# A change to a kernel

A Trainium2 kernel in raw Bass. Each change is traced through the code before it is run; then its result is given, and at the end why.

## The inputs

From the reference program:

~~~python
kernel_name = 'mk_xattn_seq_d1_seqx_r2_432b35'
~~~

The reference program's inputs, by name, type and shape:

~~~text
x: float32 [16, 256, 512]
ctx_1024: float32 [16, 256, 512]
fside_BxSx2_0: float32 [16, 256, 2]
fside_BxS2x2_0: float32 [16, 256, 2]
mask_BxS2_bf1: bool [16, 256]
L0_xattn_q_norm_g: float32 [512]
L0_xattn_q_norm_b: float32 [512]
L0_xattn_kv_norm_g: float32 [512]
L0_xattn_kv_norm_b: float32 [512]
L0_xattn_in_proj_w: float32 [1536, 512]
L0_xattn_in_proj_b: float32 [1536]
L0_xattn_out_proj_w: float32 [512, 512]
L0_xattn_out_proj_b: float32 [512]
L0_xattn_spatial_scale: float32 [16]
L0_xattn_spatial_offset: float32 [16]
L0_xattn_mlp_norm_g: float32 [512]
L0_xattn_mlp_norm_b: float32 [512]
L0_xattn_mlp_w1: float32 [2048, 512]
L0_xattn_mlp_b1: float32 [2048]
L0_xattn_mlp_w2: float32 [512, 2048]
L0_xattn_mlp_b2: float32 [512]
~~~

## The kernel

This version passes the check below. Parts that the changes do not touch are left out, as marked.

~~~python
from contextlib import ExitStack
import concourse.bass as bass
from concourse import mybir
F32 = mybir.dt.float32
F32R = mybir.dt.float32r
BF16 = mybir.dt.bfloat16
F16 = mybir.dt.float16
U8 = mybir.dt.uint8
ALU = mybir.AluOpType
ACT = mybir.ActivationFunctionType
P = 128
LN_EPS = 1e-05
P_SCALE = 2.0 ** 14
HI, LO = 0, 1
PASSES = ((HI, HI), (HI, LO), (LO, HI))
PV_PASSES = ((0, 0), (0, 1), (0, 2), (1, 0), (1, 1))
class Signal:
    def __init__(self, sem, step=1):
        self.sem, self.step, self.count = sem, step, 0
class Queue:
    def __init__(self):
        self.ops, self.seen = [], {}
    def wait(self, *marks):
        for mark in marks:
            if mark is None:
                continue
            signal, value = mark
            if self.seen.get(id(signal), 0) < value:
                self.seen[id(signal)] = value
                self.ops.append(lambda e, s=signal.sem, v=value: e.wait_ge(s, v))
    def do(self, make, signal=None):
        if signal is None:
            self.ops.append(make)
            return None
        signal.count += signal.step
        self.ops.append(lambda e, s=signal: make(e).then_inc(s.sem, s.step))
        return signal, signal.count
# ... lines 38 to 40 left out
def build_block(nc, x, ctx, tok_xy, q_xy, mask, w_qkv, w_o, w_1, w_2, cols, b_o, b_2, sp_scale, sp_offset, out, x1_dram):
    B, L, D = x.shape
    T = ctx.shape[1]
    H = sp_scale.shape[1]
    HD = D // H
    FF = w_1.shape[1]
    KT = D // P
    LC, TC = L // P, T // P
    HG, HPG = H // 4, 4
    MT = FF // P
    N_ITEMS = B * H
    GROUP_TOK = 512
    N_GROUPS = B * L // GROUP_TOK
    GT = GROUP_TOK // P
# ... lines 55 to 57 left out
    with es:
        ARENA = 16512
        top = [ARENA]
        def sb(name, shape, dt, at=None):
            size = mybir.dt.size(dt)
            for s in shape[1:]:
                size *= s
            off = top[0] if at is None else at
            if at is None:
                top[0] += (size + 31) // 32 * 32
                assert top[0] <= 229344, (name, top[0])
            return nc.alloc_sbuf_tensor_at(name, shape, dt, offset=off)
# ... lines 70 to 72 left out
        offset_sb = sb("offset", [P, H], F32)
        q_neg = sb("q_neg", [P, B * LC * 2], F32)
        gq = sb("gq", [P, KT], F32)
        bias_qkv = sb("bias_qkv", [P, 12], F32)
        bias_1 = sb("bias_1", [P, MT], F32)
        neg_half = sb("neg_half", [P, 4], F32)
        stats = sb("stats", [P, 4, 6], F32)
        mean_var = sb("mean_var", [P, 4, 2], F32)
# ... lines 81 to 96 stand in the diff
        x1_t = sb("x1_t", [P, 2, D], F32)
# ... lines 98 to 104 stand in the diff
        PT_RING = 6
        pT = sb("pT", [P, PT_RING, 2, TC * L], F16)
        top[0] = phase1
        w_1_sb = sb("w_1_sb", [P, 2, KT, FF], F32R)
        w_2_sb = sb("w_2_sb", [P, 2, MT, D], F32R)
        hT = sb("hT", [P, 2, 2, KT, GROUP_TOK], F32R)
        hid = sb("hid", [P, 3, 2, GROUP_TOK], F32R)
# ... lines 112 to 119 stand in the diff
        ps_s = [bank("ps_s0"), bank("ps_s1")]
        ps_pt = [bank("ps_pt0"), bank("ps_pt1")]
        ps_pv = bank("ps_pv")
        ps_tr = bank("ps_tr")
        ps_qk = bank("ps_qk")
        ps_vo = bank("ps_vo")
        def sig(name, step=1):
            return Signal(es.enter_context(nc.semaphore(name)), step)
        def dsig(name):
            return sig(name, 16)
        pe, act, dve, pool, sp = Queue(), Queue(), Queue(), Queue(), Queue()
        s_cols, s_small, s_bo = dsig("s_cols"), dsig("s_small"), dsig("s_bo")
        cols_in = sp.do(lambda e: e.dma_start(cols_sb[:], cols), s_cols)
        small_in = None
        for dst, src in ((scale_neg[:], sp_scale.to_broadcast([P, H])), (offset_sb[:], sp_offset.to_broadcast([P, H])),
                         (q_neg[:], q_xy)):
            small_in = sp.do(lambda e, d=dst, s=src: e.dma_start(d, s), s_small)
        G_Q, B_Q, G_KV, B_KV, B_IN, G_M, B_M, B_1 = 0, 4, 8, 12, 16, 28, 32, 36
        s_id, s_cst = sig("s_id"), sig("s_cst")
        pool.wait(pool.do(lambda e: e.memset(ident[:], 0.0), s_id))
# ... lines 140 to 146 stand in the diff
        dve.do(lambda e: e.tensor_scalar(scale_neg[:], scale_neg[:], -1.0, None, ALU.mult), s_cst)
        gq_done = dve.do(lambda e: e.tensor_scalar(gq[:], cols_sb[:, G_Q:G_Q + KT], SCORE_SCALE, None, ALU.mult), s_cst)
        consts_done = dve.do(lambda e: e.tensor_scalar(q_neg[:], q_neg[:], -1.0, None, ALU.mult), s_cst)
        s_w = [dsig("s_w0"), dsig("s_w1")]
        s_w_hi, s_w_lo, s_bmm, s_bcol = sig("s_w_hi"), sig("s_w_lo"), sig("s_bmm"), sig("s_bcol")
        stages = (raw[:], soft[:, 0:4, :, :].rearrange("p a b c -> p a (b c)"))
        w_lo_done = {}
# ... lines 154 to 158 left out
        for sec in range(4):
            stage = stages[sec % 2]
            src = w_o if sec == 3 else w_qkv[:, sec * D:(sec + 1) * D]
            sp.wait(w_lo_done.get(sec - 2), bmm_done if sec >= 2 else None)
            w_in = sp.do(lambda e, d=stage, s=src.rearrange("(k p) n -> p k n", p=P): e.dma_start(d, s), s_w[sec % 2])
            if sec < 3:
                b_ln = B_Q if sec == 0 else B_KV
                pe.wait(w_in, cols_in)
                for m in range(KT):
                    for k in range(KT):
                        mm = lambda e, m=m, k=k, sec=sec, st=stage, b=b_ln: e.matmul(
                            ps_tr[:, sec * KT + m:sec * KT + m + 1], st[:, k, m * P:(m + 1) * P],
                            cols_sb[:, b + k:b + k + 1], start=(k == 0), stop=(k == KT - 1))
                        last = pe.do(mm, s_bmm if (m, k) == (KT - 1, KT - 1) else None)
                bmm_done = last
            act.wait(w_in, gq_done)
            dve.wait(w_in)
            for k in range(KT):
                hi, lo = weight_parts(sec, k)
                g = {0: gq[:, k:k + 1], 3: 1.0}.get(sec, cols_sb[:, G_KV + k:G_KV + k + 1])
                hi_done = act.do(lambda e, o=hi, i=stage[:, k, :], g=g: e.activation(o, i, ACT.Copy, scale=g), s_w_hi)
                dve.wait(hi_done, gq_done)
# ... lines 181 to 187 stand in the diff
        s_raw = [dsig(f"s_raw{i}") for i in range(4)]
        s_st, s_ag, s_ve, s_rs, s_ap = sig("s_st"), sig("s_ag"), sig("s_ve"), sig("s_rs"), sig("s_ap")
# ... lines 190 to 201 stand in the diff
        def got(*key):
            if key not in done and (key[0] in FIRST_USE or any(i < 0 for i in key[1:])):
                return None
# ... lines 205 to 215 stand in the diff
                tok_rows[:], tok_xy[b:b + 1].to_broadcast([P, 2, T])), s_xy)
# ... lines 217 to 234 stand in the diff
            for k in range(KT):
                tr = lambda e, i=i, k=k: e.transpose(ps_tr[:, k * P:(k + 1) * P], raw[:, i, k * P:(k + 1) * P], ident[:])
                last = pe.do(tr, s_xtr if k == KT - 1 else None)
            done["xtr", b, i] = last
        def x_parts(b, i):
            ring, which, tok = b % 2, i // 2, (i % 2) * P
            src = ps_tr[:].rearrange("p (k t) -> p k t", k=KT)
            hi = xT[:, ring, which, HI, :, tok:tok + P]
            lo = xT[:, ring, which, LO, :, tok:tok + P]
            act.wait(got("xtr", b, i), got("qk", 4 * (b - 2) + 3, 1), got("vproj", b - 2, 1))
            hi_done = act.do(lambda e, o=hi, s=src: e.activation(o, s, ACT.Copy), s_xhi)
            dve.wait(hi_done)
            done["xlo", b, i] = done["xlo_last",] = dve.do(lambda e, o=lo, s=src, h=hi: e.tensor_tensor(
                o, s, h.bitcast(F32), ALU.subtract), s_xlo)
        def qk_steps(G, which):
            b, hg = divmod(G, HG)
            ring = b % 2
            steps = []
            for k in range(KT):
                for wp, xp in PASSES:
# ... lines 255 to 292 stand in the diff
            m1 = dve.do(lambda e: e.tensor_scalar(row, src, 0.0, -3.0e38, ALU.is_equal, ALU.mult), s_mrow)
            done["mrow_conv", b] = m1
            dve.wait(m1)
            done["mrow", b] = dve.do(lambda e: e.tensor_scalar(row, row, 3.0e38, None, ALU.mult), s_mrow)
        def v_steps(b, tt):
            ring = b % 2
            steps = []
            for k in range(KT):
                for xp, wp in PASSES:
                    first, last = (k, xp, wp) == (0, 0, 0), (k, xp, wp) == (KT - 1,) + PASSES[-1]
                    mm = lambda e, k=k, wp=wp, xp=xp, f=first, l=last: e.matmul(
                        ps_vo[:], xT[:, ring, 1, xp, k, tt * P:(tt + 1) * P], w_qkv_sb[:, wp, k, 2 * D:3 * D], start=f, stop=l)
                    def step(mm=mm, f=first, l=last):
                        if f:
                            pe.wait(got("xlo", b, 3), got("vo_free"), w_lo_done[2])
                        r = pe.do(mm, s_v if l else None)
                        if l:
                            done["vproj", b, tt] = r
                    steps.append(step)
            return steps
        def v_split(b, tt):
# ... lines 314 to 338 stand in the diff
            act.wait(got("d2max", b))
            done["dist", b] = act.do(lambda e: e.activation(d, d, ACT.Sqrt), s_dist)
        def bias_tile(i):
            b, h = divmod(i, H)
            pool.wait(got("dist", b), got("t", i - SOFT_RING), consts_done, *(stage_free if i < SOFT_RING else ()))
            done["bias", i] = pool.do(lambda e: e.tensor_scalar(
# ... lines 345 to 355 stand in the diff
            dve.wait(got("score", i), got("bias", i), got("exp", i - SOFT_RING))
            for lc in range(LC):
                done["max", i] = done["max", i, lc] = dve.do(lambda e, lc=lc: e.tensor_tensor_reduce(
                    soft[:, i % SOFT_RING, lc, :], ps_s[i % 2][:, lc * T:(lc + 1) * T], soft[:, i % SOFT_RING, lc, :], -1.0, 3.0e38,
                    ALU.add, ALU.min, neg_max[:, i % SOFT_RING, lc:lc + 1]), s_max)
        def exps(i):
            act.wait(got("inv", i - SOFT_RING))
            for lc in range(LC):
                act.wait(got("max", i, lc))
                done["exp", i] = act.do(lambda e, lc=lc: e.activation(
                    soft[:, i % SOFT_RING, lc, :], soft[:, i % SOFT_RING, lc, :], ACT.Exp, scale=-1.0, bias=neg_max[:, i % SOFT_RING, lc:lc + 1],
                    accum_out=row_sum[:, i % SOFT_RING, lc:lc + 1]), s_exp)
        def inverse(i):
            dve.wait(got("exp", i), got("norm", i - SOFT_RING))
            done["inv", i] = dve.do(lambda e: e.reciprocal(row_inv[:, i % SOFT_RING, :], row_sum[:, i % SOFT_RING, :]), s_inv)
        def normalise(i):
            pool.wait(got("inv", i))
            for lc in range(LC):
                done["norm", i] = pool.do(lambda e, lc=lc: e.tensor_scalar(
                    soft[:, i % SOFT_RING, lc, :], soft[:, i % SOFT_RING, lc, :], row_inv[:, i % SOFT_RING, lc:lc + 1], P_SCALE, ALU.mult, ALU.mult), s_norm)
        def p_transpose(i):
            pe.wait(got("norm", i), got("ptlo", i - 2))
            for tc in range(TC):
                for lc in range(LC):
                    tr = lambda e, tc=tc, lc=lc: e.transpose(
                        ps_pt[i % 2][:, tc * L + lc * P:tc * L + (lc + 1) * P], soft[:, i % SOFT_RING, lc, tc * P:(tc + 1) * P], ident[:])
                    r = pe.do(tr, s_t if (tc, lc) == (TC - 1, LC - 1) else None)
            done["t", i] = r
        def p_parts(i):
            hi, lo = pT[:, i % PT_RING, 0, :], pT[:, i % PT_RING, 1, :]
            act.wait(got("t", i), got("pv", (i - PT_RING) // 4) if i >= PT_RING else None)
            hi_done = act.do(lambda e: e.activation(hi, ps_pt[i % 2][:], ACT.Copy), s_pthi)
# ... lines 388 to 406 stand in the diff
            done["y", G] = dve.do(lambda e: e.tensor_scalar(
                attn_y[:], ps_pv[:, 0:L], 1.0 / P_SCALE, bias_qkv[:, 2 * KT + hg:2 * KT + hg + 1], ALU.mult, ALU.add), s_y)
        def attn_parts(G):
            b, hg = divmod(G, HG)
            hi, lo = attnT[:, b % 2, HI, hg, :], attnT[:, b % 2, LO, hg, :]
            act.wait(got("y", G), got("oproj", b - 2, 1))
            hi_done = act.do(lambda e: e.activation(hi, attn_y[:], ACT.Copy), s_ahi)
            pool.wait(hi_done)
            done["alo", G] = pool.do(lambda e: e.tensor_tensor(lo, attn_y[:], hi.bitcast(F32), ALU.subtract), s_alo)
        def o_steps(b, tt):
            steps = []
            for k in range(KT):
                for ap_, wp in PASSES:
                    first, last = (k, ap_, wp) == (0, 0, 0), (k, ap_, wp) == (KT - 1,) + PASSES[-1]
                    mm = lambda e, k=k, wp=wp, ap_=ap_, f=first, l=last: e.matmul(
                        ps_vo[:], attnT[:, b % 2, ap_, k, tt * P:(tt + 1) * P], w_o_sb[:, wp, k, :], start=f, stop=l)
                    def step(mm=mm, f=first, l=last):
                        if f:
                            pe.wait(got("alo", 4 * b + 3), got("vo_free"), w_lo_done[3])
                        r = pe.do(mm, s_o if l else None)
                        if l:
# ... lines 428 to 564 stand in the diff
        s_b2 = dsig("s_b2")
# ... lines 566 to 571 stand in the diff
        ps_acc = [ps_s[0], ps_s[1], ps_pt[0], ps_pt[1]]
        ps_m1 = [ps_pv, ps_qk]
        ps_b1 = ps_vo
# ... lines 575 to 580 stand in the diff
            sp.wait(got("w1lo", m - 4), got("b1m", m - 4), got("w2lo", m - 4))
            done["w1in", m] = sp.do(lambda e: e.dma_start(
                w_stage[:, r, :].rearrange("p (k n) -> p k n", k=KT),
                w_1[:, m * P:(m + 1) * P].rearrange("(k p) n -> p k n", p=P)), s_w1[r])
            done["w2in", m] = sp.do(lambda e: e.dma_start(w_stage[:, 4 + r, :], w_2[m * P:(m + 1) * P, :]), s_w2[r])
        def weight_tile(m):
            r = m % 4
            pe.wait(got("w1in", m), got("b1", m - 1))
            for k in range(KT):
                mm = lambda e, k=k: e.matmul(ps_b1[:, m:m + 1], w_stage[:, r, k * P:(k + 1) * P],
# ... lines 591 to 593 left out
            for k in range(KT):
                hi = w_1_sb[:, HI, k, m * P:(m + 1) * P]
# ... lines 596 to 603 left out
            done["b1", m] = dve.do(lambda e: e.tensor_tensor(bias_1[:, m:m + 1], ps_b1[:, m:m + 1],
                                                             cols_sb[:, B_1 + m:B_1 + m + 1], ALU.add), s_b1)
            pool.wait(w2hi)
            done["w2lo", m] = pool.do(lambda e: e.tensor_tensor(w_2_sb[:, LO, m, :], w_stage[:, 4 + r, :],
                                                                w_2_sb[:, HI, m, :].bitcast(F32), ALU.subtract), s_w2lo)
        def g_load(g):
# ... lines 610 to 617 stand in the diff
        def g_rstd(g):
            dve.wait(got("gag", g))
            ve = dve.do(lambda e: e.tensor_scalar(var_eps[:], mean_var[:, :, 1], LN_EPS, None, ALU.add), s_gve)
            pool.wait(ve)
            done["grs", g] = pool.do(lambda e: e.tensor_tensor(rstd[:], var_eps[:], neg_half[:], ALU.pow), s_grs)
        def g_apply(g, i):
            prev = (g, i - 2) if i >= 2 else (g - 1, i + 2)
            dve.wait(got("grs", g), got("gtr", *prev))
            done["gap", g, i] = dve.do(lambda e: e.tensor_scalar(
                x1_n[:, i % 2, :], x1_g[:, g % 2, i, :], mean_var[:, i, 0:1], rstd[:, i:i + 1], ALU.subtract, ALU.mult), s_gap)
            pool.wait(got("gap", g, i), b2_in)
            done["xb", g, i] = pool.do(lambda e: e.tensor_tensor(x1_g[:, g % 2, i, :], x1_g[:, g % 2, i, :], b_2_sb[:], ALU.add), s_xb)
        def g_transpose(g, i):
            pe.wait(got("gap", g, i), got("glo_last"))
# ... lines 632 to 634 left out
            src = ps_tr[:].rearrange("p (k t) -> p k t", k=KT)
            hi, lo = [hT[:, g % 2, part, :, i * P:(i + 1) * P] for part in (HI, LO)]
            act.wait(got("gtr", g, i), got("m1", (g - 2) * MT + MT - 1),
                     *((got("w2lo", MT - 1), got("w1lo", MT - 1), got("b1m", MT - 1)) if g == 1 else ()))
            hi_done = act.do(lambda e: e.activation(hi, src, ACT.Copy), s_ghi)
            dve.wait(hi_done)
            done["glo", g, i] = done["glo_last",] = dve.do(lambda e: e.tensor_tensor(lo, src, hi.bitcast(F32), ALU.subtract), s_glo)
        def mlp_up(s):
            g, m = divmod(s, MT)
            pe.wait(got("glo", g, GT - 1), got("w1lo", m), got("gelu", s - 2))
# ... lines 645 to 658 left out
        def mlp_down(s):
            g, m = divmod(s, MT)
            pe.wait(got("hlo", s), got("w2lo", m))
            for i in range(GT):
                if m == 0:
                    pe.wait(got("out", g - 1, i))
                for hp, wp in PASSES:
                    mm = lambda e, i=i, hp=hp, wp=wp: e.matmul(
# ... lines 667 to 669 left out
                if m == MT - 1:
                    dve.wait(got("m2", s), got("xb", g, i))
                    done["out", g, i] = dve.do(lambda e, i=i: e.tensor_tensor(
                        x1_g[:, g % 2, i, :], ps_acc[i][:], x1_g[:, g % 2, i, :], ALU.add), s_out)
                    sp.wait(got("out", g, i))
                    done["gst", g, i] = sp.do(lambda e, i=i: e.dma_start(out_rows[g * GT + i], x1_g[:, g % 2, i, :]), s_st2[g % 2 * 4 + i])
        g_load(0)
# ... lines 677 to 682 stand in the diff
            g_apply(0, i)
            g_transpose(0, i)
        for m in range(2):
            weight_tile(m)
            load_weights(m + 4)
        for s in range(N_GROUPS * MT + 1):
            g, m = divmod(s, MT)
# ... lines 690 to 694 left out
                        weight_tile(w)
                    if w + 4 < MT:
                        load_weights(w + 4)
            if s >= 1:
                mlp_down(s - 1)
# ... lines 700 to 705 stand in the diff
                    g_rstd(g + 1)
                if m in (9, 10):
                    g_apply(g + 1, m - 9)
                if 11 <= m < 15:
                    g_transpose(g + 1, m - 11)
                    if m < 13:
                        g_apply(g + 1, m - 9)
        for i in range(GT):
            for g in (N_GROUPS - 2, N_GROUPS - 1):
                sp.wait(got("gst", g, i))
# ... lines 716 to 721 left out
def kernel(**inputs):
# ... lines 723 to 727 left out
    B, L, D = x.shape
# ... lines 729 to 749 left out
    for name, v in lay.items():
        arrays[f"in_{name}"] = np.ascontiguousarray(v)
        aps.append(nc.dram_tensor(f"in_{name}", v.shape, mybir.dt.from_np(v.dtype), kind="ExternalInput").ap())
# ... lines 753 to 756 left out
~~~

## The check

Each version is built for the chip and then run in the instruction-level simulator with its race detector on. The run must end, and the outputs must be finite and agree with the reference within bounds. A version can fail by a data race, a semaphore race, a deadlock, NaN or inf, wrong values, a read of memory that it has not written, or a refusal by the build. The simulator fills memory that was never written with NaN and refuses most reads of bytes that still belong to an earlier tile.

## Change 1, to the kernel above

~~~diff
--- before.py
+++ after.py
@@ -81,16 +81,17 @@
         var_eps = sb("var_eps", [P, 4], F32)
         rstd = sb("rstd", [P, 4], F32)
         phase1 = top[0]
-        b_o_sb = sb("b_o", [P, D], F32)
-        SOFT_RING = 5
+        SOFT_RING = 6
         row_stats = sb("row_stats", [P, 3, SOFT_RING, LC], F32)
         neg_max, row_sum, row_inv = [row_stats[:, i, :, :] for i in range(3)]
         w_qkv_sb = sb("w_qkv_sb", [P, 2, KT, 3 * D], F32R)
         w_o_sb = sb("w_o_sb", [P, 2, KT, D], F32R)
         xT = sb("xT", [P, 2, 2, 2, KT, L], F32R)
-        stack = sb("stack", [P, 4, 2, HPG, L], F32R)
-        qk_parts = sb("qk_parts", [P, 2, 2, L], F32R)
+        STACK_RING = 3
+        stack = sb("stack", [P, STACK_RING, HPG, 2, L], F32R)
+        qk_parts = sb("qk_parts", [P, 3, 2, L], F32R)
         v_parts = sb("v_parts", [P, 2, TC, 3, D], BF16)
+        v_rest = sb("v_rest", [P, D], F32)
         attnT = sb("attnT", [P, 2, 2, HG, L], F32R)
         attn_y = sb("attn_y", [P, L], F32)
         raw = sb("raw", [P, 4, D], F32)
@@ -98,7 +99,6 @@
         dist = sb("dist", [P, 2, LC, T], F32)
         tok_rows = sb("tok_rows", [P, 2, T], F32)
         sq = sb("sq", [P, LC, T], F32)
-        v_rest = sq[:].rearrange("p a b -> p (a b)")
         mask_u8 = sb("mask_u8", [P, T], U8)
         mask_row = sb("mask_row", [P, T], F32)
         soft = sb("soft", [P, SOFT_RING, LC, T], F32)
@@ -112,8 +112,8 @@
         gelu = sb("gelu", [P, 2, GROUP_TOK], F32)
         x1_g = sb("x1_g", [P, 2, GT, D], F32)
         x1_n = sb("x1_n", [P, 2, D], F32)
+        b_o_sb = sb("b_o", [P, D], F32)
         b_2_sb = sb("b_2", [P, D], F32)
-        hT1_at = phase1 + 2 * 2 * 4 * KT * FF // 1 * 0
         w_stage = sb("w_stage", [P, 8, D], F32, at=phase1 + (2 * KT * FF + 2 * MT * D + 2 * KT * GROUP_TOK) * 4)
         def bank(name):
             return es.enter_context(nc.psum_tensor(name, [P, 512], F32))
@@ -140,7 +140,7 @@
         ident_done = pool.do(lambda e: e.affine_select(out=ident[:], in_=ident[:], compare_op=ALU.not_equal, fill=1.0,
                                                        base=0, pattern=[[-1, P]], channel_multiplier=1), s_id)
         pool.wait(ident_done)
-        ones_done = pool.do(lambda e: e.memset(stack[96:97, :, 0, :, :].bitcast(F32), 1.0), s_id)
+        ones_done = pool.do(lambda e: e.memset(stack[96:97, :, :, 0, :].bitcast(F32), 1.0), s_id)
         pool.wait(ones_done)
         half_done = pool.do(lambda e: e.memset(neg_half[:], -0.5), s_id)
         dve.wait(cols_in, small_in)
@@ -181,7 +181,6 @@
                 w_lo_done[sec] = dve.do(lambda e, o=lo, i=stage[:, k, :], g=g, h=hi: e.scalar_tensor_tensor(
                     out=o, in0=i, scalar=g, in1=h.bitcast(F32), op0=ALU.mult, op1=ALU.subtract), s_w_lo)
         stage_free = (w_lo_done[3], w_lo_done[2], bmm_done)
-        bo_in = sp.do(lambda e: e.dma_start(b_o_sb[:], b_o.to_broadcast([P, D])), s_bo)
         dve.wait(bmm_done)
         dve.wait(dve.do(lambda e: e.tensor_tensor(bias_qkv[:], ps_tr[:, 0:12], cols_sb[:, B_IN:B_IN + 12], ALU.add), s_bcol))
         bcol_done = dve.do(lambda e: e.tensor_scalar(bias_qkv[:, 0:KT], bias_qkv[:, 0:KT], SCORE_SCALE, None, ALU.mult), s_bcol)
@@ -190,12 +189,12 @@
         s_xtr, s_xhi, s_xlo = sig("s_xtr"), sig("s_xhi"), sig("s_xlo")
         s_qk, s_qkhi, s_qklo = sig("s_qk"), sig("s_qkhi"), sig("s_qklo")
         s_stack = [dsig(f"s_stack{i}") for i in range(4)]
-        s_v, s_va, s_vr, s_vb, s_vr2, s_vc = [sig(n) for n in ("s_v", "s_va", "s_vr", "s_vb", "s_vr2", "s_vc")]
+        s_v, s_va, s_vr, s_vb, s_vc = [sig(n) for n in ("s_v", "s_va", "s_vr", "s_vb", "s_vc")]
         s_xy, s_sq, s_d2, s_dist = dsig("s_xy"), sig("s_sq"), sig("s_d2"), sig("s_dist")
         s_mu, s_mrow = dsig("s_mu"), sig("s_mrow")
         s_bias, s_score, s_max, s_exp, s_inv, s_norm = [sig(n) for n in ("s_bias", "s_score", "s_max", "s_exp", "s_inv", "s_norm")]
         s_t, s_pthi, s_ptlo, s_pv, s_y, s_ahi, s_alo = [sig(n) for n in ("s_t", "s_pthi", "s_ptlo", "s_pv", "s_y", "s_ahi", "s_alo")]
-        s_o, s_res, s_resb, s_x1 = sig("s_o"), [dsig("s_res0"), dsig("s_res1")], sig("s_resb"), sig("s_x1")
+        s_o, s_res, s_x1 = sig("s_o"), [dsig("s_res0"), dsig("s_res1")], sig("s_x1")
         s_x1st = [dsig("s_x1st0"), dsig("s_x1st1")]
         done = {}
         FIRST_USE = ("xlo_last", "qklo_last", "vo_free", "vc_last", "glo_last")
@@ -205,11 +204,10 @@
             return done[key]
         x_rows = x.rearrange("b (c p) d -> (b c) p d", p=P)
         c_rows = ctx.rearrange("b (c p) d -> (b c) p d", p=P)
-        def load_inputs(b):
-            for i in range(4):
-                src = (x_rows if i < 2 else c_rows)[b * 2 + i % 2]
-                sp.wait(got("xtr", b - 1, i), *(stage_free if b == 0 else ()))
-                done["raw", b, i] = sp.do(lambda e, i=i, s=src: e.dma_start(raw[:, i, :], s), s_raw[i])
+        def load_tile(b, i):
+            src = (x_rows if i < 2 else c_rows)[b * 2 + i % 2]
+            sp.wait(got("xtr", b - 1, i), *(stage_free if b == 0 else ()))
+            done["raw", b, i] = sp.do(lambda e: e.dma_start(raw[:, i, :], src), s_raw[i])
         def load_geometry(b):
             sp.wait(got("sq", b - 1))
             done["xy", b] = sp.do(lambda e, b=b: e.dma_start(
@@ -217,18 +215,19 @@
             sp.wait(got("mrow_conv", b - 1))
             done["mask", b] = sp.do(lambda e, b=b: e.dma_start(mask_u8[96:97, :], mask[b:b + 1, :]), s_mu)
         def norm_stats(b, i):
-            dve.wait(got("raw", b, i), got("ap", b - 1, 3))
-            st = dve.do(lambda e, i=i: e.bn_stats(stats[:, i, :], raw[:, i, :]), s_st)
+            dve.wait(got("raw", b, i), got("ap", b - 1, i), got("rstd", b - 1, i // 2))
+            st = dve.do(lambda e: e.bn_stats(stats[:, i, :], raw[:, i, :]), s_st)
             dve.wait(st)
-            done["ag", b] = dve.do(lambda e, i=i: e.bn_aggr(mean_var[:, i, :], stats[:, i, :]), s_ag)
-        def norm_rstd(b):
-            dve.wait(got("ag", b))
-            ve = dve.do(lambda e: e.tensor_scalar(var_eps[:], mean_var[:, :, 1], LN_EPS, None, ALU.add), s_ve)
-            pool.wait(ve, half_done)
-            done["rstd", b] = pool.do(lambda e: e.tensor_tensor(rstd[:], var_eps[:], neg_half[:], ALU.pow), s_rs)
+            done["ag", b, i] = dve.do(lambda e: e.bn_aggr(mean_var[:, i, :], stats[:, i, :]), s_ag)
+        def norm_rstd(b, which):
+            pair = slice(2 * which, 2 * which + 2)
+            dve.wait(got("ag", b, 2 * which + 1), got("rstd", b - 1, which))
+            ve = dve.do(lambda e: e.tensor_scalar(var_eps[:, pair], mean_var[:, pair, 1], LN_EPS, None, ALU.add), s_ve)
+            pool.wait(ve, half_done, got("ap", b - 1, 2 * which + 1))
+            done["rstd", b, which] = pool.do(lambda e: e.tensor_tensor(rstd[:, pair], var_eps[:, pair], neg_half[:, pair], ALU.pow), s_rs)
         def norm_apply(b, i):
-            dve.wait(got("rstd", b))
-            done["ap", b, i] = dve.do(lambda e, i=i: e.tensor_scalar(
+            dve.wait(got("rstd", b, i // 2))
+            done["ap", b, i] = dve.do(lambda e: e.tensor_scalar(
                 raw[:, i, :], raw[:, i, :], mean_var[:, i, 0:1], rstd[:, i:i + 1], ALU.subtract, ALU.mult), s_ap)
         def x_transpose(b, i):
             pe.wait(got("ap", b, i), got("xlo_last"), ident_done, bcol_done)
@@ -255,38 +254,42 @@
                     first, last = (k, wp, xp) == (0, 0, 0), (k, wp, xp) == (KT - 1,) + PASSES[-1]
                     col = which * D + hg * P
                     mm = lambda e, k=k, wp=wp, xp=xp, f=first, l=last, c=col: e.matmul(
-                        ps_qk[:, 0:L], w_qkv_sb[:, wp, k, c:c + P], xT[:, ring, which, xp, k, :], start=f, stop=l)
+                        ps_qk[:, which * L:(which + 1) * L], w_qkv_sb[:, wp, k, c:c + P], xT[:, ring, which, xp, k, :], start=f, stop=l)
                     def step(mm=mm, f=first, l=last):
                         if f:
-                            pe.wait(got("xlo", b, 2 * which + 1), got("qklo_last"), w_lo_done[which])
+                            pe.wait(got("xlo", b, 2 * which + 1), got("qklo_last"), w_lo_done[1])
                         r = pe.do(mm, s_qk if l else None)
                         if l:
                             done["qk", G, which] = r
                     steps.append(step)
             return steps
-        def qk_split(G, which):
-            b, hg = divmod(G, HG)
-            hi, lo = qk_parts[:, which, HI, :], qk_parts[:, which, LO, :]
-            col = bias_qkv[:, which * KT + hg:which * KT + hg + 1]
-            act.wait(got("qk", G, which), got("stack", G - 1), bcol_done)
-            hi_done = act.do(lambda e, o=hi, c=col: e.activation(o, ps_qk[:, 0:L], ACT.Identity, bias=c), s_qkhi)
+        def qk_split(G):
+            src, col, hi_of, lo_of = [], [], [], []
+            for which in range(2):
+                src.append(ps_qk[:, which * L:(which + 1) * L])
+                col.append(bias_qkv[:, which * KT + G % HG:which * KT + G % HG + 1])
+                his = slice(0, 2) if which else slice(1, 3)
+                hi_of.append(qk_parts[:, his, which, :])
+                lo_of.append(qk_parts[:, 2 if which else 0, which, :])
+            act.wait(got("qk", G, 1), got("stack", G - 1), bcol_done)
+            for which in range(2):
+                twice = src[which].rearrange("p (o l) -> p o l", o=1).to_broadcast([P, 2, L])
+                hi_done = act.do(lambda e, o=hi_of[which], i=twice, c=col[which]: e.activation(o, i, ACT.Identity, bias=c), s_qkhi)
             dve.wait(hi_done)
-            done["qklo", G, which] = done["qklo_last",] = dve.do(lambda e, o=lo, h=hi, c=col: e.scalar_tensor_tensor(
-                out=o, in0=ps_qk[:, 0:L], scalar=c, in1=h.bitcast(F32), op0=ALU.add, op1=ALU.subtract), s_qklo)
+            for which in range(2):
+                done["qklo", G] = done["qklo_last",] = dve.do(
+                    lambda e, o=lo_of[which], i=src[which], h=qk_parts[:, 1, which, :], c=col[which]: e.scalar_tensor_tensor(
+                        out=o, in0=i, scalar=c, in1=h.bitcast(F32), op0=ALU.add, op1=ALU.subtract), s_qklo)
         def stack_copies(G):
-            b, hg = divmod(G, HG)
-            slot = G % 4
-            sp.wait(got("qklo", G, 0), got("qklo", G, 1), got("score", 4 * (G - 4) + 3), got("mrow", b), ones_done)
+            b, ring = G // HG, G % STACK_RING
+            sp.wait(got("qklo", G), got("score", 4 * (G - STACK_RING) + 3), got("mrow", b), ones_done)
             for j in range(HPG):
-                for r, (qp, kp) in enumerate(PASSES_QK):
-                    base = qk_parts[32 * j:32 * j + 32, :, :, :].bitcast(F32).rearrange("p w s l -> p (w s) l")
-                    src = base[:, qp:kp + 3:kp + 2 - qp, :]
-                    dst = stack[32 * r:32 * r + 32, slot, :, j, :].bitcast(F32)
-                    sp.do(lambda e, d=dst, s=src: e.dma_start(d, s), s_stack[slot])
-            dst = stack[96:97, slot, 1, :, :].bitcast(F32)
+                src = qk_parts[32 * j:32 * j + 32, :, :, :].bitcast(F32).rearrange("p r w l -> p r (w l)")
+                dst = stack[0:96, ring, j, :, :].bitcast(F32).rearrange("p w l -> p (w l)")
+                sp.do(lambda e, d=dst, s=src: e.dma_start(d, s), s_stack[ring])
+            dst = stack[96:97, ring, :, 1, :].bitcast(F32)
             src = mask_row[96:97, :].rearrange("p (o t) -> p o t", o=1).to_broadcast([1, HPG, T])
-            done["stack", G] = sp.do(lambda e, d=dst, s=src: e.dma_start(d, s), s_stack[slot])
-        PASSES_QK = ((HI, HI), (HI, LO), (LO, HI))
+            done["stack", G] = sp.do(lambda e: e.dma_start(dst, src), s_stack[ring])
         def mask_steps(b):
             row, src = mask_row[96:97, :], mask_u8[96:97, :]
             dve.wait(got("mask", b), got("stack", 4 * b - 1))
@@ -314,25 +317,28 @@
             a, m, c = [v_parts[:, b % 2, tt, part, :] for part in range(3)]
             act.wait(got("vproj", b, tt), got("pv", 4 * (b - 2) + 3))
             va = act.do(lambda e: e.activation(a, ps_vo[:], ACT.Copy), s_va)
-            dve.wait(va, got("vc_last"), got("d2", b - 1 if b else 0))
-            r1 = done["vo_free",] = dve.do(lambda e: e.tensor_tensor(v_rest, ps_vo[:], a, ALU.subtract), s_vr)
+            dve.wait(va, got("vc_last"))
+            r1 = done["vo_free",] = dve.do(lambda e: e.tensor_tensor(v_rest[:], ps_vo[:], a, ALU.subtract), s_vr)
         def v_split_rest(b, tt):
             _, m, c = [v_parts[:, b % 2, tt, part, :] for part in range(3)]
             r1 = got("vo_free")
             act.wait(r1)
-            vb = act.do(lambda e: e.activation(m, v_rest, ACT.Copy), s_vb)
+            vb = act.do(lambda e: e.activation(m, v_rest[:], ACT.Copy), s_vb)
             pool.wait(r1, vb)
-            done["v", b, tt] = done["vc_last",] = pool.do(lambda e: e.tensor_tensor(c, v_rest, m, ALU.subtract), s_vc)
-        def dist_square(b, c, lc):
-            act.wait(got("xy", b), consts_done, got("d2", b - 1), got("bias", H * (b - 1) - 1), got("v", b, 1) if b else None)
-            dst = (dist[:, b % 2, lc, :], sq[:, lc, :])[c]
-            col = (b * LC + lc) * 2 + c
-            done["sq", b] = act.do(lambda e: e.activation(dst, tok_rows[:, c, :], ACT.Square, bias=q_neg[:, col:col + 1]), s_sq)
+            done["v", b, tt] = done["vc_last",] = pool.do(lambda e: e.tensor_tensor(c, v_rest[:], m, ALU.subtract), s_vc)
+        def dist_square(b, c):
+            act.wait(got("xy", b), consts_done, got("d2", b - 1), got("bias", H * (b - 1) - 1))
+            for lc in range(LC):
+                dst = (dist[:, b % 2, lc, :], sq[:, lc, :])[c]
+                col = (b * LC + lc) * 2 + c
+                done["sq", b] = act.do(lambda e, o=dst, q=col: e.activation(o, tok_rows[:, c, :], ACT.Square, bias=q_neg[:, q:q + 1]), s_sq)
         def dist_sum(b):
+            dve.wait(got("sq", b))
             d = dist[:, b % 2, :, :]
-            dve.wait(got("sq", b))
             done["d2", b] = dve.do(lambda e: e.tensor_tensor(d, d, sq[:], ALU.add), s_d2)
+        def dist_floor(b):
             dve.wait(got("d2", b))
+            d = dist[:, b % 2, :, :]
             done["d2max", b] = dve.do(lambda e: e.tensor_scalar(d, d, 0.0, None, ALU.max), s_d2)
         def dist_sqrt(b):
             d = dist[:, b % 2, :, :]
@@ -345,11 +351,11 @@
                 soft[:, i % SOFT_RING, :, :], dist[:, b % 2, :, :], scale_neg[:, h:h + 1], offset_sb[:, h:h + 1], ALU.mult, ALU.add), s_bias)
         def scores(i):
             b, h = divmod(i, H)
-            slot, j = (i // 4) % 4, i % 4
+            ring, j = (i // 4) % STACK_RING, i % 4
             pe.wait(got("stack", i // 4), got("max", i - 2))
             for lc in range(LC):
-                mm = lambda e, lc=lc: e.matmul(ps_s[i % 2][:, lc * T:(lc + 1) * T], stack[0:97, slot, 0, j, lc * P:(lc + 1) * P],
-                                               stack[0:97, slot, 1, j, :], start=True, stop=True)
+                mm = lambda e, lc=lc: e.matmul(ps_s[i % 2][:, lc * T:(lc + 1) * T], stack[0:97, ring, j, 0, lc * P:(lc + 1) * P],
+                                               stack[0:97, ring, j, 1, :], start=True, stop=True)
                 r = pe.do(mm, s_score if lc == LC - 1 else None)
             done["score", i] = r
         def score_max(i):
@@ -388,19 +394,17 @@
             dve.wait(hi_done)
             done["ptlo", i] = dve.do(lambda e: e.tensor_tensor(lo, ps_pt[i % 2][:], hi, ALU.subtract), s_ptlo)
         ROUNDS = [(tc, pp, vp) for tc in range(TC) for pp, vp in PV_PASSES]
-        def attend(G, first, last):
+        def attend(G):
             b, hg = divmod(G, HG)
             pe.wait(got("ptlo", 4 * G + 3), got("v", b, 1), got("y", G - 1))
-            for n in range(first, last):
-                tc, pp, vp = ROUNDS[n]
+            for n, (tc, pp, vp) in enumerate(ROUNDS):
                 for j in range(HPG):
                     h = hg * HPG + j
                     mm = lambda e, tc=tc, pp=pp, vp=vp, j=j, h=h, n=n: e.matmul(
                         ps_pv[32 * j:32 * j + 32, 0:L], v_parts[:, b % 2, tc, vp, h * HD:(h + 1) * HD],
                         pT[:, (4 * G + j) % PT_RING, pp, tc * L:(tc + 1) * L], start=(n == 0), stop=(n == len(ROUNDS) - 1))
                     r = pe.do(mm, s_pv if (n, j) == (len(ROUNDS) - 1, HPG - 1) else None)
-            if last == len(ROUNDS):
-                done["pv", G] = r
+            done["pv", G] = r
         def attn_scale(G):
             hg = G % HG
             dve.wait(got("pv", G), got("alo", G - 1), bcol_done)
@@ -428,137 +432,83 @@
                             done["oproj", b, tt] = r
                     steps.append(step)
             return steps
-        def load_residual(b, tt):
-            sp.wait(got("x1st", b - 1, tt))
-            r = sp.do(lambda e: e.dma_start(x1_t[:, tt, :], x_rows[b * 2 + tt]), s_res[tt])
-            pool.wait(r, bo_in)
-            done["res", b, tt] = pool.do(lambda e: e.tensor_tensor(x1_t[:, tt, :], x1_t[:, tt, :], b_o_sb[:], ALU.add), s_resb)
+        def load_residual(b):
+            for tt in range(LC):
+                sp.wait(got("x1st", b - 1, tt))
+                done["res", b, tt] = sp.do(lambda e, tt=tt: e.dma_start(x1_t[:, tt, :], x_rows[b * 2 + tt]), s_res[tt])
         def add_residual(b, tt):
             dve.wait(got("oproj", b, tt), got("res", b, tt))
             r = done["vo_free",] = dve.do(lambda e: e.tensor_tensor(x1_t[:, tt, :], ps_vo[:], x1_t[:, tt, :], ALU.add), s_x1)
             sp.wait(r)
             done["x1st", b, tt] = sp.do(lambda e: e.dma_start(x1_dram[b * 2 + tt], x1_t[:, tt, :]), s_x1st[tt])
-        ORDER = (2, 3, 0, 1)
-        load_inputs(0)
-        load_geometry(0)
-        for i in range(4):
-            norm_stats(0, i)
-        norm_rstd(0)
-        for i in ORDER:
-            norm_apply(0, i)
-            x_transpose(0, i)
-            x_parts(0, i)
-        load_inputs(1)
-        mask_steps(0)
-        for G in range(3):
-            for which in range(2):
-                for step in qk_steps(G, which):
-                    step()
-                qk_split(G, which)
-            stack_copies(G)
-        for c in range(2):
-            for lc in range(LC):
-                dist_square(0, c, lc)
-        dist_sum(0)
-        dist_sqrt(0)
-        load_geometry(1)
-        bias_tile(0)
-        for i in range(4):
-            norm_stats(1, i)
-        norm_rstd(1)
-        for tt in range(TC):
-            for step in v_steps(0, tt):
+        fill_vo, fill_qk = [], []
+        ITEM, GROUP, BATCH = 1, HPG, H
+        CTX, X = 1, 0
+        def fill(queue, n):
+            for step in queue[:n]:
                 step()
-            v_split(0, tt)
-            v_split_rest(0, tt)
-        for i in ORDER:
-            norm_apply(1, i)
-            x_transpose(1, i)
-            x_parts(1, i)
-        load_inputs(2)
-        scores(0)
-        fill_vo, fill_qk = [], []
-        LAST_SLOT = N_ITEMS + 19
-        for n in range(LAST_SLOT):
-            b, h = divmod(n, H)
-            G, j = divmod(n, 4)
-            if n + 1 < N_ITEMS:
-                scores(n + 1)
-            if n < N_ITEMS:
-                score_max(n)
-            if 0 <= n - 4 < N_ITEMS:
-                p_parts(n - 4)
-            if j == 2 and G + 3 < B * HG:
-                qk_split(G + 3, 0)
-            if j == 0 and 0 < G and G + 2 < B * HG:
-                qk_split(G + 2, 1)
-                stack_copies(G + 2)
-            if h in (6, 10) and b + 1 < B:
-                v_split(b + 1, h // 4 - 1)
-            if h == 14 and b >= 1:
-                add_residual(b - 1, 0)
-            if h == 2 and b >= 2:
-                add_residual(b - 2, 1)
-            if h in (8, 10, 12) and b + 2 < B:
-                x_parts(b + 2, ORDER[(h - 8) // 2])
-            if h == 0 and 0 < b and b + 1 < B:
-                x_parts(b + 1, ORDER[3])
-            if n % 4 == 2 and n >= 10 and (n - 10) // 4 < B * HG:
-                attn_scale((n - 10) // 4)
-            if 0 <= n - 1 < N_ITEMS:
-                exps(n - 1)
-            if h in (6, 10) and b + 1 < B:
-                v_split_rest(b + 1, h // 4 - 1)
-            if b + 2 < B:
-                if h < 4:
-                    norm_stats(b + 2, ORDER[h])
-                if h == 4:
-                    norm_rstd(b + 2)
-                if h in (5, 6, 8, 10):
-                    norm_apply(b + 2, ORDER[(5, 6, 8, 10).index(h)])
-            if b + 1 < B:
-                if h in (11, 12):
-                    for lc in range(LC):
-                        dist_square(b + 1, h - 11, lc)
-                if h == 6:
-                    mask_steps(b + 1)
-                if h == 13:
-                    dist_sum(b + 1)
-                if h == 14:
-                    dist_sqrt(b + 1)
-                if h == 15 and b + 2 < B:
-                    load_geometry(b + 2)
-            if 0 <= n - 1 < N_ITEMS:
-                inverse(n - 1)
-            if 0 <= n - 2 < N_ITEMS:
-                normalise(n - 2)
-            if n + 1 < N_ITEMS:
-                bias_tile(n + 1)
-            if n % 4 == 2 and n >= 10 and (n - 10) // 4 < B * HG:
-                attn_parts((n - 10) // 4)
-            if h in (3, 7) and b + 1 < B:
-                fill_vo += v_steps(b + 1, h // 4)
-            if h in (11, 15) and 0 < b <= B:
-                fill_vo += o_steps(b - 1, (h - 11) // 4)
-            if j in (0, 2) and G + 3 < B * HG:
-                fill_qk += qk_steps(G + 3, j // 2)
-            for step in fill_vo[:4]:
-                step()
-            fill_vo = fill_vo[4:]
-            if 0 <= n - 3 < N_ITEMS:
-                p_transpose(n - 3)
-            if n % 4 in (0, 1) and n >= 8 and (n - 8) // 4 < B * HG:
-                attend((n - 8) // 4, *((0, 6), (6, len(ROUNDS)))[n % 4])
-            if h in (7, 9, 11, 15) and b + 2 < B:
-                x_transpose(b + 2, ORDER[(7, 9, 11, 15).index(h)])
-            for step in fill_qk[:6]:
-                step()
-            fill_qk = fill_qk[6:]
-            if h == 15 and b + 3 < B:
-                load_inputs(b + 3)
-            if h == 4 and 0 < b <= B:
-                for tt in range(LC):
-                    load_residual(b - 1, tt)
+            del queue[:n]
+        schedule = [
+            (ITEM, -1, scores),
+            (ITEM, 0, score_max),
+            (ITEM, 4, p_parts),
+            (GROUP, -8, qk_split),
+            (GROUP, -8, stack_copies),
+            (GROUP, 10, attn_scale),
+            (BATCH, -11, lambda b: v_split(b, 0)),
+            (BATCH, -7, lambda b: v_split(b, 1)),
+            (BATCH, 29, lambda b: add_residual(b, 0)),
+            (BATCH, 33, lambda b: add_residual(b, 1)),
+        ]
+        for n, i in enumerate((2, 3, 0, 1)):
+            schedule.append((BATCH, 4 * n - 25, lambda b, i=i: x_parts(b, i)))
+        schedule += [
+            (ITEM, 1, exps),
+            (BATCH, -11, lambda b: v_split_rest(b, 0)),
+            (BATCH, -7, lambda b: v_split_rest(b, 1)),
+            (BATCH, -34, lambda b: norm_stats(b, 2)),
+            (BATCH, -30, lambda b: norm_stats(b, 3)),
+            (BATCH, -29, lambda b: norm_rstd(b, CTX)),
+            (BATCH, -27, lambda b: norm_apply(b, 2)),
+            (BATCH, -23, lambda b: norm_apply(b, 3)),
+            (BATCH, -25, lambda b: norm_stats(b, 0)),
+            (BATCH, -22, lambda b: norm_stats(b, 1)),
+            (BATCH, -21, lambda b: norm_rstd(b, X)),
+            (BATCH, -19, lambda b: norm_apply(b, 0)),
+            (BATCH, -15, lambda b: norm_apply(b, 1)),
+            (BATCH, -10, lambda b: dist_square(b, 0)),
+            (BATCH, -10, mask_steps),
+            (BATCH, -6, lambda b: dist_square(b, 1)),
+            (BATCH, -5, dist_sum),
+            (BATCH, -4, dist_floor),
+            (BATCH, -3, dist_sqrt),
+            (ITEM, 1, inverse),
+            (ITEM, 2, normalise),
+            (ITEM, -1, bias_tile),
+            (GROUP, 10, attn_parts),
+            (BATCH, -15, lambda b: fill_vo.extend(v_steps(b, 0))),
+            (BATCH, -11, lambda b: fill_vo.extend(v_steps(b, 1))),
+            (BATCH, 25, lambda b: fill_vo.extend(o_steps(b, 0))),
+            (BATCH, 29, lambda b: fill_vo.extend(o_steps(b, 1))),
+            (GROUP, -11, lambda G: fill_qk.extend(qk_steps(G, 0) + qk_steps(G, 1))),
+            (ITEM, 3, p_transpose),
+            (GROUP, 8, attend),
+        ]
+        for n, i in enumerate((2, 3, 0, 1)):
+            schedule.append((BATCH, 4 * n - 26, lambda b, i=i: x_transpose(b, i)))
+        for n, i in enumerate((2, 3, 0, 1)):
+            schedule.append((BATCH, 4 * n - 41, lambda b, i=i: load_tile(b, i)))
+        schedule += [
+            (BATCH, -17, load_geometry),
+            (BATCH, 20, load_residual),
+        ]
+        for slot in range(min(first for _, first, _ in schedule), N_ITEMS - H + 34):
+            for every, first, step in schedule:
+                k, rest = divmod(slot - first, every)
+                if rest == 0 and 0 <= k < N_ITEMS // every:
+                    step(k)
+            fill(fill_qk, 8)
+            fill(fill_vo, 4)
         phase1_end = (got("oproj", B - 1, 1), got("x1st", B - 1, 0), got("x1st", B - 1, 1), got("vo_free"))
         s_w1 = [dsig(f"s_w1_{i}") for i in range(4)]
         s_w2 = [dsig(f"s_w2_{i}") for i in range(4)]
@@ -566,6 +516,7 @@
         s_w1hi, s_w1lo, s_w2hi, s_w2lo, s_b1m, s_b1 = [sig(n) for n in ("s_w1hi", "s_w1lo", "s_w2hi", "s_w2lo", "s_b1m", "s_b1")]
         s_g = [dsig(f"s_g{i}") for i in range(8)]
         s_gst, s_gag, s_gve, s_grs, s_gap = [sig(n) for n in ("s_gst", "s_gag", "s_gve", "s_grs", "s_gap")]
+        s_gbo = sig("s_gbo")
         s_gtr, s_ghi, s_glo = sig("s_gtr"), sig("s_ghi"), sig("s_glo")
         s_m1, s_gelu, s_hhi, s_hlo, s_m2, s_xb, s_out = [sig(n) for n in ("s_m1", "s_gelu", "s_hhi", "s_hlo", "s_m2", "s_xb", "s_out")]
         s_st2 = [dsig(f"s_st2_{i}") for i in range(8)]
@@ -575,6 +526,7 @@
         out_rows = out.rearrange("b (c p) d -> (b c) p d", p=P)
         for q in (sp, act, dve, pool, pe):
             q.wait(*phase1_end)
+        bo_in = sp.do(lambda e: e.dma_start(b_o_sb[:], b_o.to_broadcast([P, D])), s_bo)
         b2_in = sp.do(lambda e: e.dma_start(b_2_sb[:], b_2.to_broadcast([P, D])), s_b2)
         def load_weights(m):
             r = m % 4
@@ -610,8 +562,11 @@
             for i in range(GT):
                 sp.wait(got("gst", g - 2, i), *[got("x1st", 2 * g + 1, tt) for tt in range(2)])
                 done["gin", g, i] = sp.do(lambda e, i=i: e.dma_start(x1_g[:, g % 2, i, :], x1_dram[g * GT + i]), s_g[g % 2 * 4 + i])
+        def g_bias(g, i):
+            pool.wait(got("gin", g, i), bo_in)
+            done["gbo", g, i] = pool.do(lambda e: e.tensor_tensor(x1_g[:, g % 2, i, :], x1_g[:, g % 2, i, :], b_o_sb[:], ALU.add), s_gbo)
         def g_stats(g, i):
-            dve.wait(got("gin", g, i), got("gap", g - 1, GT - 1))
+            dve.wait(got("gbo", g, i), got("gap", g - 1, GT - 1))
             st = dve.do(lambda e: e.bn_stats(stats[:, i, :], x1_g[:, g % 2, i, :]), s_gst)
             dve.wait(st)
             done["gag", g] = dve.do(lambda e: e.bn_aggr(mean_var[:, i, :], stats[:, i, :]), s_gag)
@@ -677,6 +632,7 @@
         for m in range(4):
             load_weights(m)
         for i in range(GT):
+            g_bias(0, i)
             g_stats(0, i)
         g_rstd(0)
         for i in range(GT):
@@ -700,6 +656,8 @@
             if g + 1 < N_GROUPS:
                 if m == 2:
                     g_load(g + 1)
+                if 3 <= m < 7:
+                    g_bias(g + 1, m - 3)
                 if 4 <= m < 8:
                     g_stats(g + 1, m - 4)
                 if m == 8:
~~~

### Trace

1. The hunks in order.
- SBUF layout: `SOFT_RING` 5→6. `stack` becomes [P,3,HPG,2,L], `qk_parts` [P,3,2,L], and `v_rest` its own tile instead of an alias of `sq`. `b_o_sb` moves to phase 2.
- `ones_done` memset index. The phase-1 `bo_in` load is removed, with `s_vr2` and `s_resb`.
- `load_tile`; `norm_stats`/`norm_rstd` split into CTX and X pairs.
- `ps_qk` uses two halves; `qk_split` handles q and k together; `stack_copies` issues 4+1 DMAs.
- `v_split` and `dist_*` waits; `scores` indices; `attend` in one piece; `load_residual` without bias.
- The hand loop is replaced by a `schedule` table with two fill queues.
- Phase 2: `bo_in`, `g_bias`, `s_gbo`.

2. Space. KT=4, D=512, L=T=256, H=16, FF=2048 fit the printed constants. Phase 1 after `phase1`: 160+49152+16384+32768+24576+6144+12288+2048+16384+1024+8192+4096+4096+2048+2048+256+1024+12288+12288 = 207264. The constants ahead of it come to about 1504 over 16512, so the top is near 225280 against 229344. The old layout, summed the same way, gives 229344, exactly the limit, which supports the shapes. Phase 2 takes 204800 and ends near 222816. `w_stage` at +147456, 16384 long, still covers exactly ring 1 of `hT`.

3. New row order in `stack`. Source `qk_parts[32j:32j+32]` is [32,3,512]; destination `stack[0:96, ring, j]` is [96,512]. In element order partition 3p+r receives (p,r). For r=0,1,2, q is lo,hi,hi (`his = slice(1,3)`, lo in 0), and k is hi,hi,lo (`slice(0,2)`, lo in 2). The three products are lo·hi, hi·hi, hi·lo. The row permutation is shared by q and k, so the contraction over 96 rows is unchanged. Row 96 has ones in w=0 and the mask in w=1, matching `scores`.

4. Is that DMA legal with differing shapes? Both sides hold 49152 elements in 2 KiB runs, and partition is dim 0 on each side; later source steps stay within a row. The Trainium skill's DMA engine page picks k dividing both slowest dims: 32 and 96 give 16, two source partitions for six destination ones, which agree. No printed line shows a builder check demanding equal shapes; this remains a risk.

5. `qk_split` operands. ACT reads PSUM through a zero-step broadcast and writes [P,2,L] F32R to SBUF. DVE takes one PSUM tensor and one SBUF tensor. `dve.wait(hi_done)` uses the second ACT count, which covers the first on the in-order queue. The next group's PE write waits `qklo_last`, now the second half. Does `start` for the k half destroy q? The PSUM page says the flag clears bits, not data, and q's group has already stopped. ACT waits `qk(G,1)` before touching the bank, so there is no bank conflict either.

6. `w_lo_done[0]` is no longer waited on for which=0; `w_lo_done[1]` on the same `s_w_lo` is a later count, hence stronger.

7. Does every `got` find its key at trace time? Group G: qk steps run in slots 4G-11..4G-9 (24 steps at 8), split and copies at 4G-8, first score at 4G-1. `score(4(G-3)+3)` is emitted at 4G-10. Item i: score and bias i-1, max i, exp/inv i+1, norm i+2, transpose i+3, `p_parts` i+4. Bias needs `t(i-6)`, slot i-3. `p_parts` needs `pv((i-6)//4)`, slot at most i+2. `attend(G)` at 4G+8 needs `ptlo(4G+3)`, slot 4G+7, and `y(G-1)`, slot 4G+6. All exist.

8. Batch tiles. Loads of 2,3,0,1 at -41,-37,-33,-29 need the previous batch's transposes at -42,-38,-34,-30. Stats -34,-30,-25,-22; rstd -29 and -21; applies -27,-23,-19,-15; transposes -26,-22,-18,-14; parts -25,-21,-17,-13. Each follows its producer. `x_parts` from -25 needs `qk(4b-5,1)`, complete at 16b-29. Q steps at 16b-11 need `xlo(b,1)` from -13. Batch 0 begins at slot -41, where negative keys return None.

9. `fill_vo`: 12 steps at 4 per slot take three slots. Starts are -15,-11 for v and 25,29 for o, which are -7,-3 modulo two batches, so they never pile up. `v_split(b,0)` at -11 follows the end at -13, and its `pv(4b-5)` was emitted at 16b-12. `add_residual` at 29 and 33 precedes the next extension in the list, so `vo_free` is current.

10. Deadlock? Every wait target is emitted earlier than the wait, and each queue keeps emission order, so no cycle can form. The last add_residual is at N-16+33, inside the exclusive bound N-16+34.

11. Norm hazards. `rstd[:,pair]` on Pool waits `ap(b-1,2w+1)`, the later apply of its pair; `var_eps` reuse waits the previous rstd. `mean_var[i]` is rewritten only after `ap(b-1,i)`.

12. `mask_row` is read by DMAs on three semaphores, but `mask_steps` waits only `stack(4b-1)`. That group's copies follow its ACT split, which waited `stack(G-1)`, so the older reads are ordered transitively. The next DMAs on one `s_stack` come three groups later, after scores that waited for the full count of 80.

13. The `sq` alias is gone, and with it the waits on `d2` and `v`. `v_rest` is protected by `vc_last`, and Pool waited on `vb`. `sq` and `tok_rows` keep `d2(b-1)` and `sq(b-1)`; `dist` keeps `bias(H*(b-1)-1)`.

14. Bias b_o. The DRAM copy now lacks it; `g_bias` adds it after `gin` and `bo_in`, and `g_stats` waits `gbo`. For group 1 the load is at m=2, bias 3..6, stats 4..7. `b_o_sb` lies at phase1+200704, over `pT`; SP waited `phase1_end`, whose oproj depends on alo, y and pv, so those reads ended. The sum enters both the norm and the residual once.

15. Late-binding lambdas: the loops bind `d`, `s`, `o`, `i`, `c` as defaults, and the final mask DMA closes over the last `dst, src`, which are the intended ones.

16. Weighing: no fault found. The riskiest new access is the [32,3,512] to [96,512] copy; its reads are closed by `sp.wait(got("qklo", G), ...)` and its row order by the shared (p,r) row. The residual doubt is a builder shape rule. The forecast is a pass.

Verdict before the run: it passes the check (chance of passing: 82 in 100).

### Result

The version passed the check.

## Why change 1 passed

A near version failed with a data race:

~~~text
PsumBankConflict: PSUM bank conflict (core 0): DVE READ(ps_qk) and the earlier Activation READ(ps_qk) both use PSUM bank 6, partitions 0-31, and nothing orders them: the earlier instruction is Activation instruction #27 and engine DVE is only synchronized with Activation instructions through #26.
Prior Instruction I-1111 : ACT Activation out=[dt.float32r@qk_parts_67_set+256:[[1536, 128], [512, 2], [1, 256]]] in=[dt.float32@ps_qk_set+256:[[512, 128], [0, 2], [1, 256]], dt.float32@bias_qkv_55_set+4:[[12, 128], [1, 1]], 1, 0] func=ActivationFunctionType.Identity  update:S[s_qkhi]++1
[cut]
~~~

From that version to this one:

~~~diff
--- before.py
+++ after.py
@@ -265,16 +265,20 @@
             return steps
         def qk_split(G):
-            hg = G % HG
+            src, col, hi_of, lo_of = [], [], [], []
             for which in range(2):
-                src = ps_qk[:, which * L:(which + 1) * L]
-                col = bias_qkv[:, which * KT + hg:which * KT + hg + 1]
-                his, lo_at = (slice(0, 2), 2) if which else (slice(1, 3), 0)
-                hi, lo = qk_parts[:, his, which, :], qk_parts[:, lo_at, which, :]
-                twice = src.rearrange("p (o l) -> p o l", o=1).to_broadcast([P, 2, L])
-                act.wait(got("qk", G, 1), got("stack", G - 1), bcol_done)
-                hi_done = act.do(lambda e, o=hi, i=twice, c=col: e.activation(o, i, ACT.Identity, bias=c), s_qkhi)
-                dve.wait(hi_done)
-                done["qklo", G] = done["qklo_last",] = dve.do(lambda e, o=lo, i=src, h=qk_parts[:, 1, which, :], c=col: e.scalar_tensor_tensor(
-                    out=o, in0=i, scalar=c, in1=h.bitcast(F32), op0=ALU.add, op1=ALU.subtract), s_qklo)
+                src.append(ps_qk[:, which * L:(which + 1) * L])
+                col.append(bias_qkv[:, which * KT + G % HG:which * KT + G % HG + 1])
+                his = slice(0, 2) if which else slice(1, 3)
+                hi_of.append(qk_parts[:, his, which, :])
+                lo_of.append(qk_parts[:, 2 if which else 0, which, :])
+            act.wait(got("qk", G, 1), got("stack", G - 1), bcol_done)
+            for which in range(2):
+                twice = src[which].rearrange("p (o l) -> p o l", o=1).to_broadcast([P, 2, L])
+                hi_done = act.do(lambda e, o=hi_of[which], i=twice, c=col[which]: e.activation(o, i, ACT.Identity, bias=c), s_qkhi)
+            dve.wait(hi_done)
+            for which in range(2):
+                done["qklo", G] = done["qklo_last",] = dve.do(
+                    lambda e, o=lo_of[which], i=src[which], h=qk_parts[:, 1, which, :], c=col[which]: e.scalar_tensor_tensor(
+                        out=o, in0=i, scalar=c, in1=h.bitcast(F32), op0=ALU.add, op1=ALU.subtract), s_qklo)
         def stack_copies(G):
             b, ring = G // HG, G % STACK_RING
~~~

The easiest place to break was `ps_qk`. Change 1 puts the q and k halves side by side in one PSUM bank, and both the Scalar and Vector engines read it. Before, ACT's k read waited for `got("qk", G, 1)`, and the k matmuls waited for `got("qklo_last")`, the q half's Vector read, so the two readers were ordered. Now both halves are multiplied before either is read, and that chain is gone.

The line that replaces it is `dve.wait(hi_done)` after the ACT loop: `hi_done` then holds the second activation's count. In-order ACT has finished both reads before the Vector engine starts either. PE stays away until `qklo_last`, the second Vector read.

The near version put `dve.wait(hi_done)` inside the loop. Its message names the earlier instruction as Activation #27, reading `ps_qk_set+256`, the k half, with DVE synchronized only through #26. The DVE read is likely the q half's `scalar_tensor_tensor`. The halves use different columns, but the message counts bank 6, partitions 0-31. That two reads of one bank and quadrant by different engines must be ordered comes from the message. The Trainium skill's PSUM page agrees, listing ScalarE read with VectorE read as a measured collision. The near version on a chip: not run.

The trace in hindsight. The forecast was right. Step 5 decided it: it quoted `dve.wait(hi_done)` and noted that this is the second ACT count. It used that only to cover the first high part, though; its "no bank conflict" rested on the wait for `qk(G,1)`, which keeps PE away and not the Vector engine, so the ACT-against-DVE risk was closed only in part. Step 16 named the stack copy as riskiest instead. The result settles step 4's doubt for this build: the [32,3,512] to [96,512] copy is accepted. The total in step 2 rests on left-out constants, and "Every wait target is emitted earlier" in step 10 partly on phase-2 lines left out.

To carry over. When two PSUM results come to share one bank and quadrant and are drained by two engines, check that each engine's reads are ordered against all of the other engine's reads of that bank and quadrant, not just against the read of the half it needs; here the second engine waits for the first engine's last read.
